# A change to a kernel

A Trainium2 kernel in Tile for eight cores. Each change is traced through the code before it is run; then its result is given, and at the end why.

## The kernel

This version passes the check below.

~~~python
import numpy as np
import ml_dtypes
from concourse import mybir
import concourse.bass as bass
BF = mybir.dt.bfloat16
F32 = mybir.dt.float32
ACT = mybir.ActivationFunctionType
ALU = mybir.AluOpType
AX = mybir.AxisListType
def input_shard_spec():
    return {
        "x": (("core_a",), ("core_b", "hbm"), None),
        "ctx_1024": (("core_a",), None, None),
    }
def _consts():
    ident = np.eye(128, dtype=np.float32)
    p = np.arange(128)[:, None]
    h = np.arange(16)[None, :]
    mask = (p // 8 == h).astype(np.float32)
    emask = np.stack([(h == 4 * j + p // 32) for j in range(4)], axis=1).astype(np.float32)
    return np.concatenate([ident, mask, emask.reshape(128, 64)], axis=1).astype(ml_dtypes.bfloat16)
def kernel(tc, ins, outs):
    nc = tc.nc
    out = outs[0]
    x, ctx = ins["x"], ins["ctx_1024"]
    Wq, Wk, Wv, Wo = (ins["L0_xattn_" + n] for n in ("Wq", "Wk", "Wv", "Wo"))
    bq, bk, bv = (ins["L0_xattn_" + n] for n in ("bq", "bk", "bv"))
    Wg, W1, b1, W2, b2 = (ins["L0_ffn_" + n] for n in ("Wg", "W1", "b1", "W2", "b2"))
    cdram = nc.inline_tensor(_consts(), name="kconsts")
    with tc.sbuf_pool(name="sb", bufs=1) as sb, tc.psum_pool(name="ps", bufs=1) as ps:
        def S(shape, dt, name):
            return sb.tile(shape, dt, name=name)
        x_sb = S([128, 128], BF, "x_sb")
        ctx_sb = S([32, 128], BF, "ctx_sb")
        wk_sb, wq_sb, wv_sb, wo_sb = (S([128, 128], BF, n) for n in ("wk_sb", "wq_sb", "wv_sb", "wo_sb"))
        cst = S([128, 208], BF, "cst")
        brow = S([1, 384], BF, "brow")
        grow = S([1, 2], BF, "grow")
        wg_sb = S([8, 128], BF, "wg_sb")
        b1_sb = S([8, 512], BF, "b1_sb")
        b2_sb = S([8, 128], BF, "b2_sb")
        w1_sb = S([128, 8, 512], BF, "w1_sb")
        w2_sb = S([128, 8, 4, 128], BF, "w2_sb")
        nc.sync.dma_start(out=ctx_sb[:], in_=ctx[0])
        nc.scalar.dma_start(out=x_sb[:], in_=x[0])
        nc.sync.dma_start(out=wk_sb[:], in_=Wk[:, :])
        nc.scalar.dma_start(out=cst[:], in_=cdram[:, :])
        nc.sync.dma_start(out=wq_sb[:], in_=Wq[:, :])
        nc.gpsimd.dma_start(out=brow[:, 0:128], in_=bk[None, :])
        nc.gpsimd.dma_start(out=brow[:, 128:256], in_=bq[None, :])
        nc.sync.dma_start(out=wv_sb[:], in_=Wv[:, :])
        nc.sync.dma_start(out=wo_sb[:], in_=Wo[:, :])
        nc.gpsimd.dma_start(out=brow[:, 256:384], in_=bv[None, :])
        nc.gpsimd.dma_start(out=grow[:, 0:1], in_=ins["g_xattn"][None, :])
        nc.gpsimd.dma_start(out=grow[:, 1:2], in_=ins["g_ffn"][None, :])
        nc.gpsimd.dma_start(out=b1_sb[:], in_=b1[:, :])
        nc.gpsimd.dma_start(out=wg_sb[:], in_=Wg[:, :])
        nc.gpsimd.dma_start(out=b2_sb[:], in_=b2[:, :])
        for e in range(0, 8, 4):
            nc.sync.dma_start(out=w1_sb[:, e:e + 4, :], in_=W1[e:e + 4].rearrange("e h i -> h e i"))
        for e in range(0, 8, 4):
            nc.sync.dma_start(out=w2_sb[:, e:e + 4], in_=W2[e:e + 4].rearrange("e (p c) h -> p e c h", c=4))
        ident = cst[:, 0:128]
        mask16 = cst[:, 128:144]
        emask = cst[:, 144:208].rearrange("p (j h) -> p j h", j=4)
        ones = S([1, 128], BF, "ones")
        nc.vector.memset(ones[:], 1.0)
        eps = S([128, 1], F32, "eps")
        nc.vector.memset(eps[:], 1e-5)
        mhalf = S([128, 1], F32, "mhalf")
        nc.vector.memset(mhalf[:], -0.5)
        E16 = S([16, 16, 32], BF, "E16")
        nc.gpsimd.tensor_copy(E16[:], cst[0:16, 0:16].unsqueeze(2).to_broadcast([16, 16, 32]))
        E16f = E16[:].rearrange("p h m -> p (h m)")
        nc.scalar.preload_act_table_set("exp_and_others")
        def rstd(var_ap, name):
            v = S([128, 1], F32, name + "v")
            nc.vector.tensor_scalar(v[:], var_ap, 1e-5, None, op0=ALU.add)
            r = S([128, 1], F32, name + "r")
            nc.gpsimd.tensor_tensor(r[:], v[:], mhalf[:], op=ALU.pow)
            return r
        def bank(n, dt, name):
            return ps.tile([128, 512 if dt == F32 else 1024], dt, name=name, offset=2048 * n)
        tA = bank(0, BF, "tA")
        tB = bank(4, BF, "tB")
        m1 = bank(1, F32, "m1")
        nc.tensor.transpose(tA[:, 0:32], ctx_sb[:], ident[0:32, 0:32])
        nc.tensor.transpose(tA[:, 128:256], wk_sb[:], ident)
        ctxT = S([128, 32], BF, "ctxT")
        nc.vector.tensor_copy(ctxT[:], tA[:, 0:32])
        wkT = S([128, 128], BF, "wkT")
        nc.scalar.copy(wkT[:], tA[:, 128:256])
        nc.tensor.transpose(tA[:, 256:384], wq_sb[:], ident)
        wqT = S([128, 128], BF, "wqT")
        nc.scalar.copy(wqT[:], tA[:, 256:384])
        kt = m1[:, 0:32]
        nc.tensor.matmul(kt, brow[:, 0:128], ones[:, 0:32], start=True, stop=False)
        nc.tensor.matmul(kt, wkT[:], ctxT[:], start=False, stop=True)
        ktb = S([128, 32], BF, "ktb")
        nc.scalar.copy(ktb[:], kt)
        KB = S([128, 16, 32], BF, "KB")
        nc.vector.tensor_tensor(KB[:], ktb[:].unsqueeze(1).to_broadcast([128, 16, 32]),
                                mask16.unsqueeze(2).to_broadcast([128, 16, 32]), op=ALU.mult)
        st1 = S([128, 6], F32, "st1")
        nc.vector.bn_stats(st1[:], x_sb[:])
        mv1 = S([128, 2], F32, "mv1")
        nc.vector.bn_aggr(mv1[:], st1[:])
        r1 = rstd(mv1[:, 1:2], "l1")
        xn = S([128, 128], BF, "xn")
        nc.vector.tensor_scalar(xn[:], x_sb[:], mv1[:, 0:1], r1[:], op0=ALU.subtract, op1=ALU.mult)
        nc.tensor.transpose(tB[:, 0:128], xn[:], ident)
        xnT = S([128, 128], BF, "xnT")
        nc.vector.tensor_copy(xnT[:], tB[:, 0:128])
        qp = m1[:, 256:384]
        nc.tensor.matmul(qp, brow[:, 128:256], ones[:], start=True, stop=False)
        nc.tensor.matmul(qp, wqT[:], xnT[:], start=False, stop=True)
        qT = S([128, 128], BF, "qT")
        nc.vector.tensor_copy(qT[:], qp)
        sc = ps.tile([128, 16, 32], F32, name="sc", offset=4096)
        KBf = KB[:].rearrange("p h m -> p (h m)")
        nc.tensor.matmul(sc[:].rearrange("p h m -> p (h m)"), qT[:], KBf, start=True, stop=True)
        nmax = S([128, 16], BF, "nmax")
        nc.vector.tensor_reduce(nmax[:], sc[:], AX.X, ALU.max, negate=True)
        sT = bank(3, F32, "sT")
        for j in range(4):
            nc.tensor.matmul(sT[:, 128 * j:128 * j + 128], KBf[:, 128 * j:128 * j + 128], qT[:],
                             start=(j == 0), stop=False, skip_group_check=True)
        nc.tensor.transpose(tB[0:16, 512:640], nmax[:], ident)
        nmT = S([16, 128], BF, "nmT")
        nc.vector.tensor_copy(nmT[:], tB[0:16, 512:640])
        for j in range(4):
            nc.tensor.matmul(sT[:, 128 * j:128 * j + 128], E16f[:, 128 * j:128 * j + 128], nmT[:],
                             start=False, stop=(j == 3), skip_group_check=True)
        pT = S([128, 512], BF, "pT")
        nc.scalar.activation(pT[:], sT[:], ACT.Exp, scale=8 ** -0.5)
        nc.tensor.transpose(tA[:, 384:512], wv_sb[:], ident)
        wvT = S([128, 128], BF, "wvT")
        nc.scalar.copy(wvT[:], tA[:, 384:512])
        ctxT4 = S([128, 4, 32], BF, "ctxT4")
        nc.gpsimd.tensor_copy(ctxT4[:], ctxT[:].unsqueeze(1).to_broadcast([128, 4, 32]))
        v4 = m1[:, 128:256]
        nc.tensor.matmul(v4, ones[:], brow[:, 256:384], start=True, stop=False, skip_group_check=True)
        nc.tensor.matmul(v4, ctxT4[:].rearrange("p j m -> p (j m)"), wvT[:], start=False, stop=True, skip_group_check=True)
        v4b = S([128, 128], BF, "v4b")
        nc.scalar.copy(v4b[:], v4)
        VBE = S([128, 4, 144], BF, "VBE")
        nc.gpsimd.tensor_copy(VBE[:, :, 128:144], emask)
        for j in range(4):
            nc.vector.tensor_tensor(VBE[:, j, 0:128].rearrange("p (h d) -> p h d", h=16),
                                    v4b[:].rearrange("p (h d) -> p h d", h=16),
                                    emask[:, j].unsqueeze(2).to_broadcast([128, 16, 8]), op=ALU.mult)
        gps = m1[:, 384:386]
        nc.tensor.matmul(gps, ones[:], grow[:], start=True, stop=True)
        tg = S([128, 2], F32, "tg")
        nc.scalar.activation(tg[:], gps, ACT.Tanh)
        wop = tA[:, 512:640]
        nc.tensor.transpose(wop, wo_sb[:], ident)
        woT = S([128, 128], BF, "woT")
        nc.vector.tensor_scalar(woT[:], wop, tg[:, 0:1], None, op0=ALU.mult)
        nc.tensor.transpose(tA[:, 640:648], wg_sb[:], ident[0:8, 0:8])
        wgT = S([128, 8], BF, "wgT")
        nc.vector.tensor_copy(wgT[:], tA[:, 640:648])
        av = ps.tile([128, 144], F32, name="av", offset=5 * 2048)
        for j in range(4):
            nc.tensor.matmul(av[:], pT[:, 128 * j:128 * j + 128], VBE[:, j], start=(j == 0), stop=(j == 3))
        rs = S([128, 16], F32, "rs")
        nc.vector.reciprocal(rs[:], av[:, 128:144])
        o_n = S([128, 128], BF, "o_n")
        nc.vector.tensor_tensor(o_n[:].rearrange("p (h d) -> p h d", h=16),
                                av[:, 0:128].rearrange("p (h d) -> p h d", h=16),
                                rs[:].unsqueeze(2).to_broadcast([128, 16, 8]), op=ALU.mult)
        nc.tensor.transpose(tB[:, 128:256], o_n[:], ident)
        oT = S([128, 128], BF, "oT")
        nc.vector.tensor_copy(oT[:], tB[:, 128:256])
        x2 = bank(6, F32, "x2")
        nc.tensor.matmul(x2[:, 0:128], ident, x_sb[:], start=True, stop=False)
        nc.tensor.matmul(x2[:, 0:128], oT[:], woT[:], start=False, stop=True)
        st2 = S([128, 6], F32, "st2")
        nc.vector.bn_stats(st2[:], x2[:, 0:128])
        mv2 = S([128, 2], F32, "mv2")
        nc.vector.bn_aggr(mv2[:], st2[:])
        r2 = rstd(mv2[:, 1:2], "l2")
        xm = S([128, 128], BF, "xm")
        nc.vector.tensor_scalar(xm[:], x2[:, 0:128], mv2[:, 0:1], r2[:], op0=ALU.subtract, op1=ALU.mult)
        nc.tensor.transpose(tB[:, 256:384], xm[:], ident)
        xmT = S([128, 128], BF, "xmT")
        nc.vector.tensor_copy(xmT[:], tB[:, 256:384])
        x2s = S([128, 128], F32, "x2s")
        nc.scalar.copy(x2s[:], x2[:, 0:128])
        lgp = x2[:, 128:136]
        nc.tensor.matmul(lgp, xmT[:], wgT[:], start=True, stop=True, skip_group_check=True)
        lg = S([128, 8], F32, "lg")
        nc.vector.tensor_copy(lg[:], lgp)
        top = S([128, 8], F32, "top")
        nc.vector.max(top[:], lg[:])
        dl = S([128, 1], F32, "dl")
        nc.vector.tensor_tensor(dl[:], top[:, 0:1], top[:, 1:2], op=ALU.subtract)
        th = S([128, 1], F32, "th")
        nc.scalar.activation(th[:], dl[:], ACT.Tanh, scale=0.5)
        wab = S([128, 2], F32, "wab")
        nc.vector.tensor_scalar(wab[:, 0:1], th[:], 0.5, 0.5, op0=ALU.mult, op1=ALU.add)
        nc.vector.tensor_scalar(wab[:, 1:2], th[:], -0.5, 0.5, op0=ALU.mult, op1=ALU.add)
        nc.vector.tensor_scalar(wab[:], wab[:], tg[:, 1:2], None, op0=ALU.mult)
        big = S([128, 8], F32, "big")
        g1 = S([128, 8], F32, "g1")
        nc.vector.tensor_scalar(g1[:], lg[:], top[:, 0:1], wab[:, 0:1], op0=ALU.is_equal, op1=ALU.mult)
        g2 = S([128, 8], F32, "g2")
        nc.vector.tensor_scalar(g2[:], lg[:], top[:, 1:2], wab[:, 1:2], op0=ALU.is_equal, op1=ALU.mult)
        G = S([128, 8], F32, "G")
        nc.vector.tensor_tensor(G[:], g1[:], g2[:], op=ALU.add)
        Gb = S([128, 8], BF, "Gb")
        nc.vector.tensor_copy(Gb[:], G[:])
        nc.tensor.transpose(tB[0:8, 384:512], Gb[:], ident)
        GT = S([8, 128], BF, "GT")
        nc.vector.tensor_copy(GT[:], tB[0:8, 384:512])
        gb = x2[:, 256:384]
        nc.tensor.matmul(gb, GT[:], b2_sb[:], start=True, stop=True, skip_group_check=True)
        acc = S([128, 128], F32, "acc0")
        nc.vector.tensor_tensor(acc[:], gb, x2s[:], op=ALU.add)
        mine = S([128, 128], BF, "mine")
        b1v = b1_sb[:].rearrange("e (p c) -> e p c", c=4)
        for e in range(8):
            hp = bank((7, 0, 2, 3, 5)[e % 5], F32, "hp%d" % e)
            w1v = w1_sb[:, e, :].rearrange("k (p c) -> k p c", c=4)
            ind = ident[0:8, e:e + 1].to_broadcast([8, 128])
            for c in range(4):
                nc.tensor.matmul(hp[:, 128 * c:128 * c + 128], b1v[:, :, c], ind,
                                 start=(c == 0), stop=False, skip_group_check=True)
            for c in range(4):
                nc.tensor.matmul(hp[:, 128 * c:128 * c + 128], w1v[:, :, c], xmT[:],
                                 start=False, stop=(c == 3), skip_group_check=True)
            hT = sb.tile([128, 512], BF, name="hT", tag="hT", bufs=3)
            nc.scalar.activation(hT[:], hp[:], ACT.Gelu)
            op = ps.tile([128, 128], F32, name="op%d" % e, offset=2048 * (1, 4)[e % 2])[:]
            for c in range(4):
                nc.tensor.matmul(op, hT[:, 128 * c:128 * c + 128], w2_sb[:, e, c],
                                 start=(c == 0), stop=(c == 3), skip_group_check=True)
            nacc = mine if e == 7 else sb.tile([128, 128], F32, name="acc", tag="acc", bufs=2)
            nc.vector.scalar_tensor_tensor(nacc[:], op, G[:, e:e + 1], acc[:], op0=ALU.mult, op1=ALU.add)
            acc = nacc
        every = S([128, 1024], BF, "every")
        with tc.collective(replica_groups=[list(range(8))], shared_outs=[every[:]], sems=1) as cc:
            (recv,) = cc.sems
            n = cc.remote_dma_broadcast_einops(every[:], mine[:], remote_sem=recv,
                                               repeat="R (a b) f -> S (R a) (b f)", sizes={"b": 8})
            cc.wait_inc(recv, n, acquire=[every[:]])
        of = out[:, :, :].flatten().rearrange("(p f) -> p f", p=128)
        nc.sync.dma_start(out=of, in_=every[:])
~~~

## The check

Each version is built for the chip and then run in the instruction-level simulator with its race detector on. The run must end, and the outputs must be finite and agree with the reference within bounds. A version can fail by a data race, a semaphore race, a deadlock, NaN or inf, wrong values, a read of memory that it has not written, or a refusal by the build. The simulator fills memory that was never written with NaN and refuses most reads of bytes that still belong to an earlier tile. Tile gives a tile its slot at its first write; tiles of one tag take their slots in the order in which the code first writes them, while other ready work may be reordered; a deadlock over slots is found when the kernel is built.

## Change 1, to the kernel above

~~~diff
--- before.py
+++ after.py
@@ -4,245 +4,330 @@
 import concourse.bass as bass
 BF = mybir.dt.bfloat16
 F32 = mybir.dt.float32
+U32 = mybir.dt.uint32
 ACT = mybir.ActivationFunctionType
 ALU = mybir.AluOpType
 AX = mybir.AxisListType
+ENG = mybir.EngineType
 def input_shard_spec():
     return {
         "x": (("core_a",), ("core_b", "hbm"), None),
         "ctx_1024": (("core_a",), None, None),
     }
-def _consts():
-    ident = np.eye(128, dtype=np.float32)
-    p = np.arange(128)[:, None]
-    h = np.arange(16)[None, :]
-    mask = (p // 8 == h).astype(np.float32)
-    emask = np.stack([(h == 4 * j + p // 32) for j in range(4)], axis=1).astype(np.float32)
-    return np.concatenate([ident, mask, emask.reshape(128, 64)], axis=1).astype(ml_dtypes.bfloat16)
 def kernel(tc, ins, outs):
+    with tc.sbuf_pool(name="sb", bufs=1) as sb, tc.psum_pool(name="ps", bufs=1) as ps:
+        body(tc, ins, outs, sb, ps)
+def body(tc, ins, outs, sb, ps):
     nc = tc.nc
     out = outs[0]
     x, ctx = ins["x"], ins["ctx_1024"]
     Wq, Wk, Wv, Wo = (ins["L0_xattn_" + n] for n in ("Wq", "Wk", "Wv", "Wo"))
     bq, bk, bv = (ins["L0_xattn_" + n] for n in ("bq", "bk", "bv"))
     Wg, W1, b1, W2, b2 = (ins["L0_ffn_" + n] for n in ("Wg", "W1", "b1", "W2", "b2"))
-    cdram = nc.inline_tensor(_consts(), name="kconsts")
-    with tc.sbuf_pool(name="sb", bufs=1) as sb, tc.psum_pool(name="ps", bufs=1) as ps:
+    V, A, P, T, SY = nc.vector, nc.scalar, nc.gpsimd, nc.tensor, nc.sync
+    every = sb.tile([128, 1024], BF, name="every")
+    with tc.manual_schedule(engines={ENG.PE, ENG.Activation, ENG.DVE, ENG.Pool, ENG.SP}):
         def S(shape, dt, name):
             return sb.tile(shape, dt, name=name)
+        def bank(n, dt, name):
+            return ps.tile([128, 512 if dt == F32 else 1024], dt, name=name, offset=2048 * n)
+        def mm(o, l, r, start, stop):
+            return T.matmul(o, l, r, start=start, stop=stop, skip_group_check=True)
         x_sb = S([128, 128], BF, "x_sb")
-        ctx_sb = S([32, 128], BF, "ctx_sb")
+        ctx_sb = S([128, 128], BF, "ctx_sb")
         wk_sb, wq_sb, wv_sb, wo_sb = (S([128, 128], BF, n) for n in ("wk_sb", "wq_sb", "wv_sb", "wo_sb"))
-        cst = S([128, 208], BF, "cst")
-        brow = S([1, 384], BF, "brow")
-        grow = S([1, 2], BF, "grow")
-        wg_sb = S([8, 128], BF, "wg_sb")
-        b1_sb = S([8, 512], BF, "b1_sb")
-        b2_sb = S([8, 128], BF, "b2_sb")
+        BR = S([128, 512], BF, "BR")
+        wg_sb = S([128, 128], BF, "wg_sb")
+        b2_sb = S([128, 128], BF, "b2_sb")
         w1_sb = S([128, 8, 512], BF, "w1_sb")
         w2_sb = S([128, 8, 4, 128], BF, "w2_sb")
-        nc.sync.dma_start(out=ctx_sb[:], in_=ctx[0])
-        nc.scalar.dma_start(out=x_sb[:], in_=x[0])
-        nc.sync.dma_start(out=wk_sb[:], in_=Wk[:, :])
-        nc.scalar.dma_start(out=cst[:], in_=cdram[:, :])
-        nc.sync.dma_start(out=wq_sb[:], in_=Wq[:, :])
-        nc.gpsimd.dma_start(out=brow[:, 0:128], in_=bk[None, :])
-        nc.gpsimd.dma_start(out=brow[:, 128:256], in_=bq[None, :])
-        nc.sync.dma_start(out=wv_sb[:], in_=Wv[:, :])
-        nc.sync.dma_start(out=wo_sb[:], in_=Wo[:, :])
-        nc.gpsimd.dma_start(out=brow[:, 256:384], in_=bv[None, :])
-        nc.gpsimd.dma_start(out=grow[:, 0:1], in_=ins["g_xattn"][None, :])
-        nc.gpsimd.dma_start(out=grow[:, 1:2], in_=ins["g_ffn"][None, :])
-        nc.gpsimd.dma_start(out=b1_sb[:], in_=b1[:, :])
-        nc.gpsimd.dma_start(out=wg_sb[:], in_=Wg[:, :])
-        nc.gpsimd.dma_start(out=b2_sb[:], in_=b2[:, :])
-        for e in range(0, 8, 4):
-            nc.sync.dma_start(out=w1_sb[:, e:e + 4, :], in_=W1[e:e + 4].rearrange("e h i -> h e i"))
-        for e in range(0, 8, 4):
-            nc.sync.dma_start(out=w2_sb[:, e:e + 4], in_=W2[e:e + 4].rearrange("e (p c) h -> p e c h", c=4))
-        ident = cst[:, 0:128]
-        mask16 = cst[:, 128:144]
-        emask = cst[:, 144:208].rearrange("p (j h) -> p j h", j=4)
-        ones = S([1, 128], BF, "ones")
-        nc.vector.memset(ones[:], 1.0)
+        dummy = S([128, 512], BF, "dummy")
+        ident = S([128, 128], BF, "ident")
+        cent = S([128, 128], BF, "cent")
+        V.memset(dummy[:], 0.0)
+        V.memset(ctx_sb[:], 0.0)
+        V.memset(BR[:], 0.0)
+        V.memset(wg_sb[:], 0.0)
+        V.memset(b2_sb[:], 0.0)
+        SY.dma_start(out=x_sb[:], in_=x[0])
+        A.dma_start(out=ctx_sb[0:32, :], in_=ctx[0])
+        SY.dma_start(out=wk_sb[:], in_=Wk[:, :])
+        A.dma_start(out=wq_sb[:], in_=Wq[:, :])
+        SY.dma_start(out=wv_sb[:], in_=Wv[:, :])
+        A.dma_start(out=BR[0:8, :], in_=b1[:, :])
+        SY.dma_start(out=wo_sb[:], in_=Wo[:, :])
+        A.preload_act_table_set("natural_log_exp_and_others")
+        for e in range(0, 8, 2):
+            SY.dma_start(out=w1_sb[:, e:e + 2, :], in_=W1[e:e + 2].rearrange("e h i -> h e i"))
+        for e in range(0, 8, 2):
+            SY.dma_start(out=w2_sb[:, e:e + 2], in_=W2[e:e + 2].rearrange("e (p c) h -> p e c h", c=4))
+        P.memset(ident[:], 0.0)
+        P.affine_select(out=ident[:], in_=ident[:], compare_op=ALU.not_equal, fill=1.0, base=0,
+                        pattern=[[-1, 128]], channel_multiplier=1)
+        P.dma_start(out=BR[10:11, 0:128], in_=bk[None, :])
+        P.dma_start(out=BR[11:12, 0:128], in_=bq[None, :])
+        P.dma_start(out=BR[9:10, 0:1], in_=ins["g_xattn"][None, :])
+        P.dma_start(out=BR[9:10, 1:2], in_=ins["g_ffn"][None, :])
+        P.dma_start(out=BR[8:9, 0:128], in_=bv[None, :])
+        mask16 = S([128, 16], BF, "mask16")
+        P.memset(mask16[:], 1.0)
+        P.affine_select(out=mask16[:], in_=mask16[:], compare_op=ALU.is_ge, fill=0.0, base=0,
+                        pattern=[[-8, 16]], channel_multiplier=1)
+        P.affine_select(out=mask16[:], in_=mask16[:], compare_op=ALU.is_ge, fill=0.0, base=7,
+                        pattern=[[8, 16]], channel_multiplier=-1)
+        kmask = S([128, 16, 32], BF, "kmask")
+        P.tensor_copy(kmask[:], mask16[:].unsqueeze(2).to_broadcast([128, 16, 32]))
+        P.dma_start(out=wg_sb[0:8, :], in_=Wg[:, :])
+        P.dma_start(out=b2_sb[0:8, :], in_=b2[:, :])
+        em = S([128, 4, 16], BF, "em")
+        P.memset(em[:], 1.0)
+        P.affine_select(out=em[:], in_=em[:], compare_op=ALU.is_ge, fill=0.0, base=0,
+                        pattern=[[128, 4], [-32, 16]], channel_multiplier=1)
+        P.affine_select(out=em[:], in_=em[:], compare_op=ALU.is_ge, fill=0.0, base=31,
+                        pattern=[[-128, 4], [32, 16]], channel_multiplier=-1)
+        E16 = S([128, 16, 32], BF, "E16")
+        P.tensor_copy(E16[:], ident[:, 0:16].unsqueeze(2).to_broadcast([128, 16, 32]))
+        E16f = E16[:].rearrange("p h m -> p (h m)")
+        ef = S([128, 4, 16, 8], BF, "ef")
+        for j in range(4):
+            P.tensor_copy(ef[:, j], em[:, j].unsqueeze(2).to_broadcast([128, 16, 8]))
+        iota = S([128, 8], F32, "iota")
+        P.iota(iota[:], pattern=[[1, 8]], base=0, channel_multiplier=0, allow_small_or_imprecise_dtypes=True)
+        nmA = S([128, 128], BF, "nmA")
+        nmB = S([128, 128], BF, "nmB")
+        V.memset(nmA[:], 0.0)
+        V.memset(nmB[:], 0.0)
+        ones = S([128, 128], BF, "ones")
+        V.memset(ones[:], 1.0)
         eps = S([128, 1], F32, "eps")
-        nc.vector.memset(eps[:], 1e-5)
-        mhalf = S([128, 1], F32, "mhalf")
-        nc.vector.memset(mhalf[:], -0.5)
-        E16 = S([16, 16, 32], BF, "E16")
-        nc.gpsimd.tensor_copy(E16[:], cst[0:16, 0:16].unsqueeze(2).to_broadcast([16, 16, 32]))
-        E16f = E16[:].rearrange("p h m -> p (h m)")
-        nc.scalar.preload_act_table_set("exp_and_others")
-        def rstd(var_ap, name):
-            v = S([128, 1], F32, name + "v")
-            nc.vector.tensor_scalar(v[:], var_ap, 1e-5, None, op0=ALU.add)
-            r = S([128, 1], F32, name + "r")
-            nc.gpsimd.tensor_tensor(r[:], v[:], mhalf[:], op=ALU.pow)
-            return r
-        def bank(n, dt, name):
-            return ps.tile([128, 512 if dt == F32 else 1024], dt, name=name, offset=2048 * n)
-        tA = bank(0, BF, "tA")
-        tB = bank(4, BF, "tB")
-        m1 = bank(1, F32, "m1")
-        nc.tensor.transpose(tA[:, 0:32], ctx_sb[:], ident[0:32, 0:32])
-        nc.tensor.transpose(tA[:, 128:256], wk_sb[:], ident)
+        V.memset(eps[:], 1e-5)
+        Gb = S([128, 128], BF, "Gb")
+        V.memset(Gb[:], 0.0)
+        hp = {}
+        hp[2] = bank(7, F32, "hp2")
+        def warm(k, n=512):
+            for _ in range(k):
+                mm(hp[2][:, 0:n], dummy[:, 0:128], dummy[:, 0:n], True, True)
+        def sel(r, n):
+            return ident[:, r:r + 1].to_broadcast([128, n])
+        b1v = BR[:].rearrange("e (p c) -> e p c", c=4)
+        def prefill(e):
+            for c in range(4):
+                mm(hp[e][:, 128 * c:128 * c + 128], b1v[:, :, c], sel(e, 128), c == 0, False)
+        warm(4)
+        st1 = S([128, 6], F32, "st1")
+        V.bn_stats(st1[:], x_sb[:])
+        mv1 = S([128, 2], F32, "mv1")
+        V.bn_aggr(mv1[:], st1[:])
+        xc = S([128, 128], BF, "xc")
+        V.tensor_scalar(xc[:], x_sb[:], mv1[:, 0:1], None, op0=ALU.subtract)
+        t0 = bank(0, BF, "t0")
+        T.transpose(t0[:, 0:128], ctx_sb[:], ident[:])
+        T.transpose(t0[:, 128:256], wk_sb[:], ident[:])
         ctxT = S([128, 32], BF, "ctxT")
-        nc.vector.tensor_copy(ctxT[:], tA[:, 0:32])
         wkT = S([128, 128], BF, "wkT")
-        nc.scalar.copy(wkT[:], tA[:, 128:256])
-        nc.tensor.transpose(tA[:, 256:384], wq_sb[:], ident)
+        A.copy(wkT[:], t0[:, 128:256])
+        V.tensor_copy(ctxT[:], t0[:, 0:32])
+        ln1 = S([128, 1], F32, "ln1")
+        r1 = S([128, 1], F32, "r1")
+        A.activation(ln1[:], mv1[:, 1:2], ACT.Ln, bias=eps[:])
+        A.activation(r1[:], ln1[:], ACT.Exp, scale=-0.5)
+        t1 = bank(1, BF, "t1")
+        T.transpose(t1[:, 0:128], wq_sb[:], ident[:])
+        t3 = bank(3, BF, "t3")
+        T.transpose(t3[:, 0:128], xc[:], ident[:])
         wqT = S([128, 128], BF, "wqT")
-        nc.scalar.copy(wqT[:], tA[:, 256:384])
-        kt = m1[:, 0:32]
-        nc.tensor.matmul(kt, brow[:, 0:128], ones[:, 0:32], start=True, stop=False)
-        nc.tensor.matmul(kt, wkT[:], ctxT[:], start=False, stop=True)
+        A.copy(wqT[:], t1[:, 0:128])
+        xcT = S([128, 128], BF, "xcT")
+        V.tensor_copy(xcT[:], t3[:, 0:128])
+        kt = bank(2, F32, "kt")
+        mm(kt[:, 0:32], wkT[:], ctxT[:], True, False)
+        mm(kt[:, 0:32], BR[:, 0:128], sel(10, 32), False, True)
         ktb = S([128, 32], BF, "ktb")
-        nc.scalar.copy(ktb[:], kt)
+        V.tensor_copy(ktb[:], kt[:, 0:32])
+        dg1 = S([128, 128], BF, "dg1")
+        V.tensor_scalar(dg1[:], ident[:], r1[:], None, op0=ALU.mult)
         KB = S([128, 16, 32], BF, "KB")
-        nc.vector.tensor_tensor(KB[:], ktb[:].unsqueeze(1).to_broadcast([128, 16, 32]),
-                                mask16.unsqueeze(2).to_broadcast([128, 16, 32]), op=ALU.mult)
-        st1 = S([128, 6], F32, "st1")
-        nc.vector.bn_stats(st1[:], x_sb[:])
-        mv1 = S([128, 2], F32, "mv1")
-        nc.vector.bn_aggr(mv1[:], st1[:])
-        r1 = rstd(mv1[:, 1:2], "l1")
-        xn = S([128, 128], BF, "xn")
-        nc.vector.tensor_scalar(xn[:], x_sb[:], mv1[:, 0:1], r1[:], op0=ALU.subtract, op1=ALU.mult)
-        nc.tensor.transpose(tB[:, 0:128], xn[:], ident)
-        xnT = S([128, 128], BF, "xnT")
-        nc.vector.tensor_copy(xnT[:], tB[:, 0:128])
-        qp = m1[:, 256:384]
-        nc.tensor.matmul(qp, brow[:, 128:256], ones[:], start=True, stop=False)
-        nc.tensor.matmul(qp, wqT[:], xnT[:], start=False, stop=True)
+        V.tensor_tensor(KB[:], ktb[:].unsqueeze(1).to_broadcast([128, 16, 32]), kmask[:], op=ALU.mult)
+        KBf = KB[:].rearrange("p h m -> p (h m)")
+        rb = bank(4, F32, "rb")
+        mm(rb[:, 0:128], ones[:], dg1[:], True, True)
+        q0 = bank(0, F32, "q0")
+        mm(q0[:, 0:128], wqT[:], xcT[:], True, True)
+        rbs = S([128, 128], F32, "rbs")
+        A.copy(rbs[:], rb[:, 0:128])
+        bqp = bank(1, F32, "bqp")
+        mm(bqp[:, 0:128], BR[:, 0:128], sel(11, 128), True, True)
+        bqb = S([128, 128], BF, "bqb")
+        A.copy(bqb[:], bqp[:, 0:128])
         qT = S([128, 128], BF, "qT")
-        nc.vector.tensor_copy(qT[:], qp)
-        sc = ps.tile([128, 16, 32], F32, name="sc", offset=4096)
-        KBf = KB[:].rearrange("p h m -> p (h m)")
-        nc.tensor.matmul(sc[:].rearrange("p h m -> p (h m)"), qT[:], KBf, start=True, stop=True)
-        nmax = S([128, 16], BF, "nmax")
-        nc.vector.tensor_reduce(nmax[:], sc[:], AX.X, ALU.max, negate=True)
-        sT = bank(3, F32, "sT")
+        V.tensor_tensor(qT[:], q0[:, 0:128], rbs[:], op=ALU.mult)
+        sA, sB = bank(2, F32, "sA"), bank(3, F32, "sB")
+        sTA, sTB = bank(1, F32, "sTA"), bank(0, F32, "sTB")
+        mm(sA[:, 0:256], bqb[:], KBf[:, 0:256], True, False)
+        mm(sB[:, 0:256], bqb[:], KBf[:, 256:512], True, False)
+        mm(sA[:, 0:256], qT[:], KBf[:, 0:256], False, True)
+        mm(sB[:, 0:256], qT[:], KBf[:, 256:512], False, True)
+        V.tensor_reduce(nmA[:, 0:8], sA[:, 0:256].rearrange("p (h m) -> p h m", h=8), AX.X, ALU.max, negate=True)
+        V.tensor_reduce(nmB[:, 8:16], sB[:, 0:256].rearrange("p (h m) -> p h m", h=8), AX.X, ALU.max, negate=True)
+        for s, o in ((sTA, 0), (sTB, 2)):
+            for j in range(2):
+                k = KBf[:, 128 * (o + j):128 * (o + j) + 128]
+                mm(s[:, 128 * j:128 * j + 128], k, bqb[:], j == 0, False)
+                mm(s[:, 128 * j:128 * j + 128], k, qT[:], False, False)
+        nt = bank(4, BF, "nt")
+        pT = S([128, 512], BF, "pT")
+        nmTs = []
+        for i, (nm, s) in enumerate(((nmA, sTA), (nmB, sTB))):
+            T.transpose(nt[:, 128 * i:128 * i + 128], nm[:], ident[:])
+            nmT = S([128, 128], BF, "nmT%d" % i)
+            A.copy(nmT[:], nt[:, 128 * i:128 * i + 128])
+            for j in range(2):
+                mm(s[:, 128 * j:128 * j + 128], E16f[:, 256 * i + 128 * j:256 * i + 128 * j + 128], nmT[:],
+                   False, j == 1)
+        A.activation(pT[:, 0:256], sTA[:, 0:256], ACT.Exp, scale=8 ** -0.5)
+        A.activation(pT[:, 256:512], sTB[:, 0:256], ACT.Exp, scale=8 ** -0.5)
+        t5 = bank(5, BF, "t5")
+        T.transpose(t5[:, 0:128], wv_sb[:], ident[:])
+        T.transpose(t5[:, 128:256], wg_sb[:], ident[:])
+        wvT = S([128, 128], BF, "wvT")
+        V.tensor_copy(wvT[:], t5[:, 0:128])
+        wgT = S([128, 8], BF, "wgT")
+        V.tensor_copy(wgT[:], t5[:, 128:136])
+        ctxT4 = S([128, 4, 32], BF, "ctxT4")
+        P.tensor_copy(ctxT4[:], ctxT[:].unsqueeze(1).to_broadcast([128, 4, 32]))
+        v4 = bank(6, F32, "v4")
+        mm(v4[:, 0:128], ctxT4[:].rearrange("p j m -> p (j m)"), wvT[:], True, False)
+        mm(v4[:, 0:128], sel(8, 128), BR[:, 0:128], False, True)
+        mm(v4[:, 128:130], sel(9, 128), BR[:, 0:2], False, True)
+        v4b = S([128, 128], BF, "v4b")
+        V.tensor_copy(v4b[:], v4[:, 0:128])
+        tg = S([128, 2], F32, "tg")
+        A.activation(tg[:], v4[:, 128:130], ACT.Exp, scale=2.0)
+        V.tensor_scalar(tg[:], tg[:], 1e30, 1.0, op0=ALU.min, op1=ALU.add)
+        V.reciprocal(tg[:], tg[:])
+        V.tensor_scalar(tg[:], tg[:], -2.0, 1.0, op0=ALU.mult, op1=ALU.add)
+        hg = S([128, 2], F32, "hg")
+        V.tensor_scalar(hg[:, 0:1], tg[:, 1:2], 0.5, None, op0=ALU.mult)
+        V.tensor_scalar(hg[:, 1:2], tg[:, 1:2], -0.5, None, op0=ALU.mult)
+        VB = S([128, 4, 128], BF, "VB")
+        V.tensor_tensor(VB[:], v4b[:].unsqueeze(1).to_broadcast([128, 4, 128]),
+                        ef[:].rearrange("p j h d -> p j (h d)"), op=ALU.mult)
+        V.tensor_scalar(cent[:], ident[:], -1.0 / 128, None, op0=ALU.add)
+        wop = bank(5, F32, "wop")
+        mm(wop[:, 0:128], wo_sb[:], cent[:], True, True)
+        mm(wop[:, 128:256], wo_sb[:], ident[:], False, True)
+        woT = S([128, 256], BF, "woT")
+        V.tensor_scalar(woT[:], wop[:, 0:256], tg[:, 0:1], None, op0=ALU.mult)
+        xtp = bank(6, BF, "xtp")
+        T.transpose(xtp[:, 0:128], x_sb[:], ident[:])
+        xT = S([128, 128], BF, "xT")
+        V.tensor_copy(xT[:], xtp[:, 0:128])
+        smp, otp = bank(2, F32, "smp"), bank(3, F32, "otp")
         for j in range(4):
-            nc.tensor.matmul(sT[:, 128 * j:128 * j + 128], KBf[:, 128 * j:128 * j + 128], qT[:],
-                             start=(j == 0), stop=False, skip_group_check=True)
-        nc.tensor.transpose(tB[0:16, 512:640], nmax[:], ident)
-        nmT = S([16, 128], BF, "nmT")
-        nc.vector.tensor_copy(nmT[:], tB[0:16, 512:640])
+            mm(smp[:, 0:128], ef[:, j].rearrange("p h d -> p (h d)"), pT[:, 128 * j:128 * j + 128], j == 0, j == 3)
         for j in range(4):
-            nc.tensor.matmul(sT[:, 128 * j:128 * j + 128], E16f[:, 128 * j:128 * j + 128], nmT[:],
-                             start=False, stop=(j == 3), skip_group_check=True)
-        pT = S([128, 512], BF, "pT")
-        nc.scalar.activation(pT[:], sT[:], ACT.Exp, scale=8 ** -0.5)
-        nc.tensor.transpose(tA[:, 384:512], wv_sb[:], ident)
-        wvT = S([128, 128], BF, "wvT")
-        nc.scalar.copy(wvT[:], tA[:, 384:512])
-        ctxT4 = S([128, 4, 32], BF, "ctxT4")
-        nc.gpsimd.tensor_copy(ctxT4[:], ctxT[:].unsqueeze(1).to_broadcast([128, 4, 32]))
-        v4 = m1[:, 128:256]
-        nc.tensor.matmul(v4, ones[:], brow[:, 256:384], start=True, stop=False, skip_group_check=True)
-        nc.tensor.matmul(v4, ctxT4[:].rearrange("p j m -> p (j m)"), wvT[:], start=False, stop=True, skip_group_check=True)
-        v4b = S([128, 128], BF, "v4b")
-        nc.scalar.copy(v4b[:], v4)
-        VBE = S([128, 4, 144], BF, "VBE")
-        nc.gpsimd.tensor_copy(VBE[:, :, 128:144], emask)
-        for j in range(4):
-            nc.vector.tensor_tensor(VBE[:, j, 0:128].rearrange("p (h d) -> p h d", h=16),
-                                    v4b[:].rearrange("p (h d) -> p h d", h=16),
-                                    emask[:, j].unsqueeze(2).to_broadcast([128, 16, 8]), op=ALU.mult)
-        gps = m1[:, 384:386]
-        nc.tensor.matmul(gps, ones[:], grow[:], start=True, stop=True)
-        tg = S([128, 2], F32, "tg")
-        nc.scalar.activation(tg[:], gps, ACT.Tanh)
-        wop = tA[:, 512:640]
-        nc.tensor.transpose(wop, wo_sb[:], ident)
-        woT = S([128, 128], BF, "woT")
-        nc.vector.tensor_scalar(woT[:], wop, tg[:, 0:1], None, op0=ALU.mult)
-        nc.tensor.transpose(tA[:, 640:648], wg_sb[:], ident[0:8, 0:8])
-        wgT = S([128, 8], BF, "wgT")
-        nc.vector.tensor_copy(wgT[:], tA[:, 640:648])
-        av = ps.tile([128, 144], F32, name="av", offset=5 * 2048)
-        for j in range(4):
-            nc.tensor.matmul(av[:], pT[:, 128 * j:128 * j + 128], VBE[:, j], start=(j == 0), stop=(j == 3))
-        rs = S([128, 16], F32, "rs")
-        nc.vector.reciprocal(rs[:], av[:, 128:144])
-        o_n = S([128, 128], BF, "o_n")
-        nc.vector.tensor_tensor(o_n[:].rearrange("p (h d) -> p h d", h=16),
-                                av[:, 0:128].rearrange("p (h d) -> p h d", h=16),
-                                rs[:].unsqueeze(2).to_broadcast([128, 16, 8]), op=ALU.mult)
-        nc.tensor.transpose(tB[:, 128:256], o_n[:], ident)
+            mm(otp[:, 0:128], VB[:, j], pT[:, 128 * j:128 * j + 128], j == 0, j == 3)
+        lsm = S([128, 128], F32, "lsm")
+        A.activation(lsm[:], smp[:, 0:128], ACT.Ln)
+        rsm = S([128, 128], F32, "rsm")
+        A.activation(rsm[:], lsm[:], ACT.Exp, scale=-1.0)
+        x2 = bank(4, F32, "x2")
+        mm(x2[:, 0:128], xT[:], cent[:], True, False)
+        mm(x2[:, 128:256], xT[:], ident[:], False, False)
         oT = S([128, 128], BF, "oT")
-        nc.vector.tensor_copy(oT[:], tB[:, 128:256])
-        x2 = bank(6, F32, "x2")
-        nc.tensor.matmul(x2[:, 0:128], ident, x_sb[:], start=True, stop=False)
-        nc.tensor.matmul(x2[:, 0:128], oT[:], woT[:], start=False, stop=True)
-        st2 = S([128, 6], F32, "st2")
-        nc.vector.bn_stats(st2[:], x2[:, 0:128])
-        mv2 = S([128, 2], F32, "mv2")
-        nc.vector.bn_aggr(mv2[:], st2[:])
-        r2 = rstd(mv2[:, 1:2], "l2")
-        xm = S([128, 128], BF, "xm")
-        nc.vector.tensor_scalar(xm[:], x2[:, 0:128], mv2[:, 0:1], r2[:], op0=ALU.subtract, op1=ALU.mult)
-        nc.tensor.transpose(tB[:, 256:384], xm[:], ident)
+        V.tensor_tensor(oT[:], otp[:, 0:128], rsm[:], op=ALU.mult)
+        mm(x2[:, 0:256], oT[:], woT[:], False, True)
+        sq = S([128, 128], F32, "sq")
+        ss = S([128, 1], F32, "ss")
+        A.activation(sq[:], x2[:, 0:128], ACT.Square, accum_out=ss[:])
+        ln2 = S([128, 1], F32, "ln2")
+        r2 = S([128, 1], F32, "r2")
+        A.activation(ln2[:], ss[:], ACT.Ln, scale=1.0 / 128, bias=eps[:])
+        A.activation(r2[:], ln2[:], ACT.Exp, scale=-0.5)
+        A.preload_act_table_set("gelu_and_others")
+        x2c = S([128, 128], BF, "x2c")
+        V.tensor_copy(x2c[:], x2[:, 0:128])
+        dg2 = S([128, 128], BF, "dg2")
+        V.tensor_scalar(dg2[:], ident[:], r2[:], None, op0=ALU.mult)
+        xmp = bank(1, F32, "xmp")
+        mm(xmp[:, 0:128], x2c[:], dg2[:], True, True)
         xmT = S([128, 128], BF, "xmT")
-        nc.vector.tensor_copy(xmT[:], tB[:, 256:384])
+        V.tensor_copy(xmT[:], xmp[:, 0:128])
         x2s = S([128, 128], F32, "x2s")
-        nc.scalar.copy(x2s[:], x2[:, 0:128])
-        lgp = x2[:, 128:136]
-        nc.tensor.matmul(lgp, xmT[:], wgT[:], start=True, stop=True, skip_group_check=True)
+        V.tensor_copy(x2s[:], x2[:, 128:256])
+        hbank = (5, 6, 7, 0, 2, 3, 5, 6)
+        for e in range(6):
+            if e != 2:
+                hp[e] = bank(hbank[e], F32, "hp%d" % e)
+            prefill(e)
+        hT = {}
+        def up(e):
+            w1v = w1_sb[:, e, :].rearrange("k (p c) -> k p c", c=4)
+            for c in range(4):
+                mm(hp[e][:, 128 * c:128 * c + 128], w1v[:, :, c], xmT[:], False, c == 3)
+            hT[e] = S([128, 512], BF, "hT%d" % e)
+            A.activation(hT[e][:], hp[e][:], ACT.Gelu)
+        acc = [x2s]
+        mine = S([128, 128], BF, "mine")
+        def down(e, o):
+            for c in range(4):
+                mm(o, hT[e][:, 128 * c:128 * c + 128], w2_sb[:, e, c], c == 0, c == 3)
+            na = mine if e == 7 else S([128, 128], F32, "acc%d" % e)
+            V.scalar_tensor_tensor(na[:], o, G[:, e:e + 1], acc[0][:], op0=ALU.mult, op1=ALU.add)
+            acc[0] = na
+        up(0)
+        lgp = bank(1, F32, "lgp")
+        mm(lgp[:, 0:8], xmT[:], wgT[:], True, True)
+        up(1)
         lg = S([128, 8], F32, "lg")
-        nc.vector.tensor_copy(lg[:], lgp)
+        V.tensor_copy(lg[:], lgp[:, 0:8])
         top = S([128, 8], F32, "top")
-        nc.vector.max(top[:], lg[:])
+        V.max(top[:], lg[:])
         dl = S([128, 1], F32, "dl")
-        nc.vector.tensor_tensor(dl[:], top[:, 0:1], top[:, 1:2], op=ALU.subtract)
+        V.tensor_tensor(dl[:], top[:, 0:1], top[:, 1:2], op=ALU.subtract)
         th = S([128, 1], F32, "th")
-        nc.scalar.activation(th[:], dl[:], ACT.Tanh, scale=0.5)
+        A.activation(th[:], dl[:], ACT.Tanh, scale=0.5)
+        idx = S([128, 8], U32, "idx")
+        V.max_index(idx[:], top[:], lg[:])
+        idf = S([128, 2], F32, "idf")
+        V.tensor_copy(idf[:], idx[:, 0:2])
         wab = S([128, 2], F32, "wab")
-        nc.vector.tensor_scalar(wab[:, 0:1], th[:], 0.5, 0.5, op0=ALU.mult, op1=ALU.add)
-        nc.vector.tensor_scalar(wab[:, 1:2], th[:], -0.5, 0.5, op0=ALU.mult, op1=ALU.add)
-        nc.vector.tensor_scalar(wab[:], wab[:], tg[:, 1:2], None, op0=ALU.mult)
-        big = S([128, 8], F32, "big")
+        V.tensor_scalar(wab[:, 0:1], th[:], hg[:, 0:1], hg[:, 0:1], op0=ALU.mult, op1=ALU.add)
+        V.tensor_scalar(wab[:, 1:2], th[:], hg[:, 1:2], hg[:, 0:1], op0=ALU.mult, op1=ALU.add)
         g1 = S([128, 8], F32, "g1")
-        nc.vector.tensor_scalar(g1[:], lg[:], top[:, 0:1], wab[:, 0:1], op0=ALU.is_equal, op1=ALU.mult)
+        V.tensor_scalar(g1[:], iota[:], idf[:, 0:1], wab[:, 0:1], op0=ALU.is_equal, op1=ALU.mult)
         g2 = S([128, 8], F32, "g2")
-        nc.vector.tensor_scalar(g2[:], lg[:], top[:, 1:2], wab[:, 1:2], op0=ALU.is_equal, op1=ALU.mult)
+        V.tensor_scalar(g2[:], iota[:], idf[:, 1:2], wab[:, 1:2], op0=ALU.is_equal, op1=ALU.mult)
         G = S([128, 8], F32, "G")
-        nc.vector.tensor_tensor(G[:], g1[:], g2[:], op=ALU.add)
-        Gb = S([128, 8], BF, "Gb")
-        nc.vector.tensor_copy(Gb[:], G[:])
-        nc.tensor.transpose(tB[0:8, 384:512], Gb[:], ident)
-        GT = S([8, 128], BF, "GT")
-        nc.vector.tensor_copy(GT[:], tB[0:8, 384:512])
-        gb = x2[:, 256:384]
-        nc.tensor.matmul(gb, GT[:], b2_sb[:], start=True, stop=True, skip_group_check=True)
-        acc = S([128, 128], F32, "acc0")
-        nc.vector.tensor_tensor(acc[:], gb, x2s[:], op=ALU.add)
-        mine = S([128, 128], BF, "mine")
-        b1v = b1_sb[:].rearrange("e (p c) -> e p c", c=4)
+        V.tensor_tensor(G[:], g1[:], g2[:], op=ALU.add)
+        V.tensor_copy(Gb[:, 0:8], G[:])
+        for e in range(2, 6):
+            up(e)
+        gtp = bank(4, BF, "gtp")
+        T.transpose(gtp[:, 0:128], Gb[:], ident[:])
+        GT = S([128, 128], BF, "GT")
+        V.tensor_copy(GT[:], gtp[:, 0:128])
+        o = [bank(1, F32, "oa"), None]
         for e in range(8):
-            hp = bank((7, 0, 2, 3, 5)[e % 5], F32, "hp%d" % e)
-            w1v = w1_sb[:, e, :].rearrange("k (p c) -> k p c", c=4)
-            ind = ident[0:8, e:e + 1].to_broadcast([8, 128])
-            for c in range(4):
-                nc.tensor.matmul(hp[:, 128 * c:128 * c + 128], b1v[:, :, c], ind,
-                                 start=(c == 0), stop=False, skip_group_check=True)
-            for c in range(4):
-                nc.tensor.matmul(hp[:, 128 * c:128 * c + 128], w1v[:, :, c], xmT[:],
-                                 start=False, stop=(c == 3), skip_group_check=True)
-            hT = sb.tile([128, 512], BF, name="hT", tag="hT", bufs=3)
-            nc.scalar.activation(hT[:], hp[:], ACT.Gelu)
-            op = ps.tile([128, 128], F32, name="op%d" % e, offset=2048 * (1, 4)[e % 2])[:]
-            for c in range(4):
-                nc.tensor.matmul(op, hT[:, 128 * c:128 * c + 128], w2_sb[:, e, c],
-                                 start=(c == 0), stop=(c == 3), skip_group_check=True)
-            nacc = mine if e == 7 else sb.tile([128, 128], F32, name="acc", tag="acc", bufs=2)
-            nc.vector.scalar_tensor_tensor(nacc[:], op, G[:, e:e + 1], acc[:], op0=ALU.mult, op1=ALU.add)
-            acc = nacc
-        every = S([128, 1024], BF, "every")
-        with tc.collective(replica_groups=[list(range(8))], shared_outs=[every[:]], sems=1) as cc:
-            (recv,) = cc.sems
-            n = cc.remote_dma_broadcast_einops(every[:], mine[:], remote_sem=recv,
-                                               repeat="R (a b) f -> S (R a) (b f)", sizes={"b": 8})
-            cc.wait_inc(recv, n, acquire=[every[:]])
-        of = out[:, :, :].flatten().rearrange("(p f) -> p f", p=128)
-        nc.sync.dma_start(out=of, in_=every[:])
+            if e in (0, 1):
+                hp[6 + e] = bank(hbank[6 + e], F32, "hp%d" % (6 + e))
+                prefill(6 + e)
+                up(6 + e)
+            if e == 0:
+                gb = bank(4, F32, "gb")
+                mm(gb[:, 0:128], GT[:], b2_sb[:], True, True)
+                na = S([128, 128], F32, "accb")
+                V.tensor_tensor(na[:], gb[:, 0:128], acc[0][:], op=ALU.add)
+                acc[0] = na
+                down(0, o[0][:, 0:128])
+                o[1] = bank(4, F32, "ob")
+            else:
+                down(e, o[e % 2][:, 128 * (e // 2):128 * (e // 2) + 128])
+    with tc.collective(replica_groups=[list(range(8))], shared_outs=[every[:]], sems=1) as cc:
+        (recv,) = cc.sems
+        n = cc.remote_dma_broadcast_einops(every[:], mine[:], remote_sem=recv,
+                                           repeat="R (a b) f -> S (R a) (b f)", sizes={"b": 8})
+        cc.wait_inc(recv, n, acquire=[every[:]])
+    of = out[:, :, :].flatten().rearrange("(p f) -> p f", p=128)
+    nc.sync.dma_start(out=of, in_=every[:])
~~~

### Trace

1. Hunks in order.
   - Header: adds `U32` and `ENG`, drops `_consts` and moves the work to `body`. `every` is now allocated first, outside `tc.manual_schedule`.
   - Loads: small operands are padded to 128 rows (`ctx_sb`, `wg_sb`, `b2_sb`). All biases except b2, and both gates, go into `BR` [128,512]: rows 0-7 b1, 8 bv, 9 gates, 10 bk, 11 bq.
   - Constants: Pool builds `ident`, `mask16`, `em`, `E16`, `ef`, `iota`.
   - Attention: banks 0-6, scores split into `sA/sB` and `sTA/sTB`, normalisation done transposed.
   - Second norm: centred by matmul with `cent`, both forms in `x2` (bank 4).
   - Experts: `hp` in banks 5, 6, 7, 0, 2, 3, 5, 6; outputs in `oa` (bank 1) and `ob` (bank 4). The gate uses `max_index`.
   - The collective is unchanged.

2. Padding: is any byte read before a write? `V.memset(ctx_sb[:], 0.0)`, and the same for `BR`, `wg_sb` and `b2_sb`, precede their partial DMAs. `nmA`, `nmB`, `Gb` and `dummy` are also cleared. `BR[8:12, 128:512]` stays zero, so there `prefill` multiplies zeros with the zeros of `sel`. `t0[:, 0:128]` is wholly written. Nothing is left unwritten.

3. Generated masks.
   - `ident`: p - i not equal to 0 keeps 0, else fill 1.0. Correct.
   - `mask16`: p - 8h >= 0 and 7 - p + 8h >= 0 give h = p//8.
   - `em`: 0 <= p + 128j - 32h <= 31 gives h = 4j + p//32. For j=0, p=0 that is h=0; for j=2, p=40, h=9; for j=3, p=127, h=15. This equals the removed `emask`.
   - `E16[k,h,m]` is 1 where k equals h, with zero rows above 15, matching the zero-padded `nmT`.

4. Row selection. `mm(kt[:, 0:32], BR[:, 0:128], sel(10, 32), False, True)` yields BR[10,i], which is bk. `sel(8, 128)` as stationary yields BR[8,n], bv on every row. `sel(9, 128)` yields the two gates. A step of 0 lies within even the fast-weight-load range.

5. Does a missing start flag accumulate onto old data? `mm(v4[:, 128:130], sel(9, 128), BR[:, 0:2], False, True)` follows a start in the same bank. The Trainium skill's page "PSUM — Partial Sum Buffer" says `first_mm` clears the bits of the whole 2 KiB bank, so columns never written since are overwritten. The same covers `wop[:, 128:256]`, `x2[:, 128:256]`, `sTA` column block 1 and `prefill` with c = 1..3. In `x2`, the last matmul over 0:256 finds both halves set and adds.

6. Does a later start destroy earlier sums? In `down`, e=2 starts at `oa[:,128:256]` after e=0 finished in 0:128. Only bits are cleared, and e=0 adds no more. e=6 ends at 384:512 in `oa` and e=7 at 384:512 in `ob`; each fits the bank. `warm` writes only `hp[2]`, and `prefill(2)` restarts that bank.

7. Bank reuse under a fixed written order: could a tile need a bank whose former tile is still used later?
   - Bank 0: t0 (last read `ctxT`), q0 (`qT`), sTB (second Exp), hp3.
   - Bank 1: t1 (`wqT`), bqp (`bqb`), sTA (first Exp), xmp (`xmT`), lgp (`lg`), oa.
   - Bank 2: kt, sA, smp (`lsm`), hp4. Bank 3: t3, sB, otp (`oT`), hp5.
   - Bank 4: rb (`rbs`), nt (second `nmT`), x2 (`x2s`), gtp (`GT`), gb (`accb`), ob. `o[1]` is named only after gb is read.
   - Bank 5: t5 (`wgT`), wop (`woT`), hp0, hp6, the last after `up(0)`. Bank 6: v4 (`tg`), xtp (`xT`), hp1, hp7 after `up(1)`. Bank 7: hp2 alone.
   In each case the former tile's last read is written before the successor's first write. All waits point backwards in written order, so no cycle arises.

8. Bank conflicts: ACT and DVE both read `t0` and `x2`, and PE writes `oa` while DVE reads other columns. Tile orders two engines on the same bank of one tensor; the order context prints no request to drop dependencies. How it is implemented is not shown, so this remains residual risk.

9. First attention half. `rb` = ones.T @ diag(r1) spreads r per token over partitions. `qT` = q0 * r, with one PSUM input and `rbs` in SBUF, so only one DVE tensor input comes from PSUM. bq enters as `bqb` in both the maximum path and the transposed scores, so they agree. For i=1, `E16f[:, 256:512]` names heads 8-15, where `nmB[:, 8:16]` holds the negated maxima.

10. Second half. `smp[hd,t]` sums each head's keys; every row has a head, so the sum is near 1 or above and Ln is finite. `VB` is masked by `ef`; `oT` = otp * exp(-ln sum). `wo_sb.T @ cent` centres over outputs; 127/128 and -1/128 are exact in bf16. Square with `accum_out` then gives the sum of centred squares, and `scale=1.0 / 128` the variance.

11. Gates: 1 - 2/(exp(2g)+1) is tanh g, bounded by min 1e30. `hg` gives 0.5 tanh g and -0.5 tanh g; `wab` becomes tanh g (1±th)/2, as before. `max_index` feeds uint32 to `idf`, compared with `iota` 0..7 exactly. Pointer scalars are pairs of fp32. `G` is written before the first call of `down`.

12. Operand legality. Pool touches only SBUF. Transposes write bf16 tiles of unit step. Every matmul operand is bf16 with at most 512 columns. `b1` moves from the Pool queue to ACT, which cannot cast. Its dtype is not printed; the weights already load uncast into bf16, which suggests no cast but does not prove it. Reduction outputs are fp32 except the bf16 maxima, a maximum as before.

13. Rounding: r1 and r2 become bf16 in the diagonal matrices. r2 scales all logits of a token equally, so order is hardly disturbed; the centred bf16 copy adds error comparable with the old `xm`. Two separate roundings could alter a near tie, a small risk.

14. Tail: acc runs x2s, accb, acc0..acc6, then `mine` at e=7. The collective reads `mine` after that write and acquires `every` before the store.

15. Weighing: no certain fault was found. The riskiest new accesses are the unstarted columns in a shared bank, closed by the start of the preceding matmul such as `mm(x2[:, 0:128], xT[:], cent[:], True, False)`. Left over are the hand-fixed order, the `b1` queue and rounding. A pass is expected.

Verdict before the run: it passes the check (chance of passing: 77 in 100).

### Result

The version passed the check.

## Why change 1 passed

A near version deadlocked:

~~~text
concourse.bass_interp.DeadlockException: Deadlock detected!
Core 0, ins I-504, BassTilePoolBoundary (release boundary of pool sb) from kernel.py::25 deadlocked waiting for instruction I-512, InstRemoteDMABroadcastHostgenTriggerAnt from kernel.py::328 to complete in instruction I-504
Core 0, ins I-505, BassTilePoolBoundary (alloc boundary of pool sb2) from kernel.py::324 deadlocked waiting for instruction I-504, BassTilePoolBoundary (release boundary of pool sb) from kernel.py::25 to complete in instruction I-505
[cut]
~~~

From that version to this one:

~~~diff
--- before.py
+++ after.py
@@ -16,4 +16,7 @@
     }
 def kernel(tc, ins, outs):
+    with tc.sbuf_pool(name="sb", bufs=1) as sb, tc.psum_pool(name="ps", bufs=1) as ps:
+        body(tc, ins, outs, sb, ps)
+def body(tc, ins, outs, sb, ps):
     nc = tc.nc
     out = outs[0]
@@ -23,6 +26,6 @@
     Wg, W1, b1, W2, b2 = (ins["L0_ffn_" + n] for n in ("Wg", "W1", "b1", "W2", "b2"))
     V, A, P, T, SY = nc.vector, nc.scalar, nc.gpsimd, nc.tensor, nc.sync
-    with tc.sbuf_pool(name="sb", bufs=1) as sb, tc.psum_pool(name="ps", bufs=1) as ps, \
-            tc.manual_schedule(engines={ENG.PE, ENG.Activation, ENG.DVE, ENG.Pool, ENG.SP}):
+    every = sb.tile([128, 1024], BF, name="every")
+    with tc.manual_schedule(engines={ENG.PE, ENG.Activation, ENG.DVE, ENG.Pool, ENG.SP}):
         def S(shape, dt, name):
             return sb.tile(shape, dt, name=name)
@@ -322,11 +325,9 @@
             else:
                 down(e, o[e % 2][:, 128 * (e // 2):128 * (e // 2) + 128])
-    with tc.sbuf_pool(name="sb2", bufs=1) as sb:
-        every = sb.tile([128, 1024], BF, name="every")
-        with tc.collective(replica_groups=[list(range(8))], shared_outs=[every[:]], sems=1) as cc:
-            (recv,) = cc.sems
-            n = cc.remote_dma_broadcast_einops(every[:], mine[:], remote_sem=recv,
-                                               repeat="R (a b) f -> S (R a) (b f)", sizes={"b": 8})
-            cc.wait_inc(recv, n, acquire=[every[:]])
-        of = out[:, :, :].flatten().rearrange("(p f) -> p f", p=128)
-        nc.sync.dma_start(out=of, in_=every[:])
+    with tc.collective(replica_groups=[list(range(8))], shared_outs=[every[:]], sems=1) as cc:
+        (recv,) = cc.sems
+        n = cc.remote_dma_broadcast_einops(every[:], mine[:], remote_sem=recv,
+                                           repeat="R (a b) f -> S (R a) (b f)", sizes={"b": 8})
+        cc.wait_inc(recv, n, acquire=[every[:]])
+    of = out[:, :, :].flatten().rearrange("(p f) -> p f", p=128)
+    nc.sync.dma_start(out=of, in_=every[:])
~~~

The place most exposed is the lifetime of `mine` and `every` around the broadcast. `mine` is a tile of pool `sb`, and the remote DMA reads it after the manually scheduled block has ended.

In the near version, `with tc.sbuf_pool(name="sb", bufs=1) as sb` closed together with `tc.manual_schedule(...)`, before the collective. `every` then came from a second pool, `sb2`. The message gives two edges: the release boundary of `sb` (I-504) waits for the remote broadcast trigger I-512, and the alloc boundary of `sb2` (I-505) waits for I-504. The closing edge is cut from the message. Likely it is that the broadcast needs `every`, which exists only after the `sb2` boundary, or stands behind that boundary in program order.

This version opens both pools in `kernel` around the whole of `body`, so `sb` is released only after the collective and the output DMA. It also takes `every = sb.tile([128, 1024], BF, name="every")` from that same pool. No pool boundary then lies between the last write of `mine` and the send that reads it. The message shows the release of `sb` waiting for the send that reads `mine`; it follows that a reader which must itself wait for a boundary depending on that release can never run.

Numerically, columns written without a start flag are kept right by the bank-wide bit clear of the preceding start, as the PSUM page states.

The trace in hindsight. The forecast was right, but the trace never examined pool scope, where the near version failed. Step 1 noted that `every` is allocated "outside `tc.manual_schedule`", and step 14 checked only data order: "The collective reads `mine` after that write". Neither asked when `sb` is released.

Steps 5 to 7 decided the numeric and bank side, and their bank lists agree with the code. 

Step 8 left the ordering under the manual schedule open and step 12 inferred the dtype of `b1`; both rested on unprinted facts. The pass settles the build, the rounding of step 13 and the race doubt for the simulator only; the chip was not run.

To carry over. When a change moves a collective or its buffers relative to a `with` pool, check that the pool holding the send's source closes only after the send, or that the send does not itself wait for a later pool's allocation boundary that depends on that pool's release.
